# A change to a kernel

A Trainium2 kernel in Tile. Each change is traced through the code before it is run; then its result is given, and at the end why.

## The inputs

The reference program's inputs, by name, type and shape:

~~~text
x: float32 [32, 512, 128]
adj: float32 [32, 512, 512]
L0_gnn_W: float32 [128, 128]
L0_gnn_b: float32 [128]
L1_gnn_W_in: float32 [128, 128]
L1_gnn_b_in: float32 [128]
L1_gnn_W_out: float32 [128, 128]
L1_gnn_b_out: float32 [128]
L1_gnn_W_node: float32 [128, 128]
L1_gnn_b_node: float32 [128]
L1_gnn_W_upd: float32 [128, 384]
L1_gnn_b_upd: float32 [128]
L2_gnn_ws0: float32 [128, 128]
L2_gnn_bs0: float32 [128]
L2_gnn_wd0: float32 [128, 128]
L2_gnn_bd0: float32 [128]
L2_gnn_wn0: float32 [128, 128]
L2_gnn_bn0: float32 [128]
L2_gnn_wu0: float32 [384, 128]
L2_gnn_bu0: float32 [128]
L2_gnn_ws1: float32 [128, 128]
L2_gnn_bs1: float32 [128]
L2_gnn_wd1: float32 [128, 128]
L2_gnn_bd1: float32 [128]
L2_gnn_wn1: float32 [128, 128]
L2_gnn_bn1: float32 [128]
L2_gnn_wu1: float32 [384, 128]
L2_gnn_bu1: float32 [128]
L2_gnn_ws2: float32 [256, 128]
L2_gnn_bs2: float32 [128]
L2_gnn_wd2: float32 [256, 128]
L2_gnn_bd2: float32 [128]
L2_gnn_wn2: float32 [256, 128]
L2_gnn_bn2: float32 [128]
L2_gnn_wu2: float32 [384, 128]
L2_gnn_bu2: float32 [128]
L2_gnn_ws3: float32 [384, 128]
L2_gnn_bs3: float32 [128]
L2_gnn_wd3: float32 [384, 128]
L2_gnn_bd3: float32 [128]
L2_gnn_wn3: float32 [384, 128]
L2_gnn_bn3: float32 [128]
L2_gnn_wu3: float32 [384, 128]
L2_gnn_bu3: float32 [128]
L3_gnn_W_msg: float32 [128, 128]
L3_gnn_b_msg: float32 [128]
L3_gnn_W_ih: float32 [384, 128]
L3_gnn_b_ih: float32 [384]
L3_gnn_W_hh: float32 [384, 128]
L3_gnn_b_hh: float32 [384]
~~~

## The kernel

This version passes the check below. Lines that stand in the diff are not repeated here, as marked.

~~~python
# ... lines 1 to 5 stand in the diff
import concourse.tile as tile
from concourse import mybir
from concourse._compat import with_exitstack
from concourse.bass_utils import run_bass_kernel_spmd
from concourse.masks import make_identity
F32 = mybir.dt.float32
AF = mybir.ActivationFunctionType
ALU = mybir.AluOpType
AX = mybir.AxisListType
P = 128
B, N, D = 32, 512, 128
NC = N // P
LN_EPS = 1e-5
# ... lines 19 to 25 stand in the diff
W_L1_UPD = W_L1_NODE + D
W_L2 = []
_at = W_L1_UPD + 3 * D
for _k in L2_CHUNKS:
    W_L2.append((_at, _at + _k * 2 * D))
    _at += _k * 3 * D
W_L3_MSG = _at
W_L3_IH = W_L3_MSG + D
W_L3_HH = W_L3_IH + 3 * D
W_COLS = W_L3_HH + 3 * D
RAW_L2 = []
_at = 0
for _k in L2_CHUNKS:
# ... lines 39 to 54 stand in the diff
    brow: bass.AP,
    out: bass.AP,
):
# ... lines 58 to 361 stand in the diff
        "brow": np.ascontiguousarray(np.concatenate(line)),
    }
    nc = bacc.Bacc("TRN2", target_bir_lowering=False, num_devices=1)
    args = [nc.dram_tensor(f"in_{k}", v.shape, F32, kind="ExternalInput").ap() for k, v in arrays.items()]
    args.append(nc.dram_tensor("out", (B, N, D), F32, kind="ExternalOutput").ap())
    with tile.TileContext(nc) as tc:
        gnn_stack(tc, *args)
    r = run_bass_kernel_spmd(nc, [{f"in_{k}": v for k, v in arrays.items()}], core_ids=[0])
    return r.results[0]["out"]
~~~

## The check

Each version is built for the chip and then run in the instruction-level simulator with its race detector on. The run must end, and the outputs must be finite and agree with the reference within bounds. A version can fail by a data race, a semaphore race, a deadlock, NaN or inf, wrong values, a read of memory that it has not written, or a refusal by the build. The simulator fills memory that was never written with NaN and refuses most reads of bytes that still belong to an earlier tile. Tile gives a tile its slot at its first write; tiles of one tag take their slots in the order in which the code first writes them, while other ready work may be reordered; a deadlock over slots is found when the kernel is built.

## Change 1, to the kernel above

~~~diff
--- before.py
+++ after.py
@@ -1,5 +1,5 @@
+import heapq
 from contextlib import ExitStack
-from itertools import chain
 import numpy as np
 import concourse.bacc as bacc
 import concourse.bass as bass
@@ -19,7 +19,7 @@
 NORM_EPS = 1e-12
 L2_CHUNKS = (1, 1, 2, 3)
 LANES = 2
-LAG = 18
+PERIOD = 72.0
 W_L0 = 0
 W_L1_IO = W_L0 + D
 W_L1_NODE = W_L1_IO + 2 * D
@@ -39,16 +39,137 @@
     RAW_L2.append((_at, _at + _k * 3 * D))
     _at += (_k + 1) * 3 * D
 RAW_COLS = _at
-C_L0, C_L1_NODE, C_L1_UPD, C_L2, C_L3_IH, C_L3_HH = 0, 1, 2, 3, 19, 22
-C_COLS = 25
-R_L1_IO, R_L3_MSG = 0, 2 * D
-R_COLS = 3 * D
+C_L1_NODE, C_L2 = 0, 1
+C_COLS = C_L2 + 4 * len(L2_CHUNKS)
+R_L0, R_L1_IO, R_L1_UPD, R_L3_MSG, R_L3_G, R_L3_HRZ = (k * D for k in (0, 1, 3, 4, 5, 9))
+R_COLS = 11 * D
+class Buf:
+    def __init__(self, plan, name, tag, shape, psum=False):
+        self.plan, self.name, self.tag, self.shape, self.psum = plan, name, tag, shape, psum
+        self.uses = []
+        self.left = 0
+        self.slot = self.old = None
+        self.tile = None
+    def ap(self):
+        if self.tile is None:
+            pool, slot = (self.plan.psum, self.slot) if self.psum else (self.plan.sb, self.slot)
+            tag = f"{'bank' if self.psum else self.tag}_{slot}"
+            self.tile = pool.tile(list(self.shape), F32, name=self.name, tag=tag, bufs=1)
+        return self.tile
+class Op:
+    __slots__ = ("engine", "us", "land", "emit", "after", "next", "waits", "bufs", "batch", "tail", "index", "ready", "key")
+class Plan:
+    BANKS = 8
+    SIGNAL = {"PE": 0.2, "DVE": 0.06, "ACT": 0.06, "POOL": 0.1, "SP": 0.0, "AQ": 0.0}
+    def __init__(self, sb, psum, slots, lane_slots):
+        self.sb, self.psum, self.slots, self.lane_slots = sb, psum, slots, lane_slots
+        self.ops, self.tags = [], {}
+        self.batch = 0
+    def buf(self, tag, shape=(P, N), name=None):
+        slots = self.slots.get(tag)
+        if slots is None:
+            tag, slots = f"{tag}_{self.batch % LANES}", self.lane_slots.get(tag, 1)
+        b = Buf(self, f"{name or tag}_{self.batch}", tag, shape)
+        made = self.tags.setdefault(tag, [])
+        b.slot, b.old = len(made) % slots, made[-slots] if len(made) >= slots else None
+        made.append(b)
+        return b
+    def bank(self, name):
+        return Buf(self, f"ps_{name}_{self.batch}", "bank", (P, N), psum=True)
+    def op(self, engine, us, emit, reads=(), writes=(), land=0.0):
+        o = Op()
+        o.engine, o.us, o.land, o.emit, o.batch = engine, us, land, emit, self.batch
+        o.after, o.next, o.bufs, o.index = {}, [], [], len(self.ops)
+        for group, written in ((reads, False), (writes, True)):
+            for item in group:
+                buf, part = item if isinstance(item, tuple) else (item, None)
+                if written and buf.old is not None:
+                    for other, _, _ in buf.old.uses:
+                        o.after[other] = True
+                for other, p, w in buf.uses:
+                    if (w or written) and other is not o and (part is None or p is None or part & p):
+                        o.after[other] = True
+                buf.uses.append((o, part, written))
+                if buf not in o.bufs:
+                    o.bufs.append(buf)
+        self.ops.append(o)
+        return o
+    def order(self):
+        for o in self.ops:
+            o.waits = len(o.after)
+            for other in o.after:
+                other.next.append(o)
+            for buf in o.bufs:
+                buf.left += 1
+        for o in reversed(self.ops):
+            own = o.us + o.land + self.SIGNAL[o.engine]
+            o.tail = own + max((n.tail for n in o.next if n.batch == o.batch), default=0.0)
+            o.key = (o.batch * PERIOD - o.tail, o.index)
+        engines = {e: [] for e in self.SIGNAL}
+        free = dict.fromkeys(engines, 0.0)
+        banks = list(range(self.BANKS))
+        events = []
+        seq = 0
+        def offer(o, at):
+            nonlocal seq
+            seq += 1
+            heapq.heappush(events, (at, seq, o, "ready"))
+        for o in self.ops:
+            o.ready = 0.0
+            if not o.waits:
+                offer(o, 0.0)
+        done = []
+        while events:
+            now = events[0][0]
+            while events and events[0][0] <= now + 1e-9:
+                _, _, o, what = heapq.heappop(events)
+                if what == "ready":
+                    heapq.heappush(engines[o.engine], (o.key, o))
+                elif what == "end":
+                    for buf in o.bufs:
+                        buf.left -= 1
+                        if buf.psum and not buf.left:
+                            banks.append(buf.slot)
+            for e, queue in engines.items():
+                if free[e] > now + 1e-9 or not queue:
+                    continue
+                held, o = [], None
+                while queue:
+                    item = heapq.heappop(queue)
+                    new = [x for x in item[1].bufs if x.psum and x.slot is None]
+                    if len(new) > len(banks):
+                        held.append(item)
+                        continue
+                    o = item[1]
+                    for x in new:
+                        x.slot = banks.pop(0)
+                    break
+                for item in held:
+                    heapq.heappush(queue, item)
+                if o is None:
+                    continue
+                done.append(o)
+                free[e] = now + o.us
+                seq += 1
+                heapq.heappush(events, (free[e], seq, o, "free"))
+                end = now + o.us + o.land
+                seq += 1
+                heapq.heappush(events, (end + self.SIGNAL[e], seq, o, "end"))
+                for n in o.next:
+                    n.waits -= 1
+                    same = n.engine == e and e not in ("SP", "AQ")
+                    n.ready = max(n.ready, now + o.us if same else end + self.SIGNAL[e])
+                    if not n.waits:
+                        offer(n, n.ready)
+        assert len(done) == len(self.ops), "the plan does not end"
+        return done
 @with_exitstack
 def gnn_stack(
     ctx: ExitStack,
     tc: tile.TileContext,
     x: bass.AP,
     adj: bass.AP,
+    adjt: bass.AP,
     w: bass.AP,
     raw: bass.AP,
     bcol: bass.AP,
@@ -58,304 +179,338 @@
     nc = tc.nc
     const = ctx.enter_context(tc.tile_pool(name="const", bufs=1))
     sb = ctx.enter_context(tc.tile_pool(name="sb", bufs=1))
-    psum = ctx.enter_context(tc.tile_pool(name="psum", bufs=8, space=bass.MemoryType.PSUM))
-    loaded = {}
-    def load(b):
-        lane = b % LANES
-        xt = sb.tile([P, NC, D], F32, name=f"x{b}", tag=f"x_{lane}", bufs=2)
-        nc.sync.dma_start(xt, x[b].rearrange("(c p) d -> p c d", p=P))
-        a = sb.tile([P, NC, N], F32, name=f"a{b}", tag=f"a_{lane}", bufs=2)
-        nc.sync.dma_start(a, adj[b].rearrange("(c p) n -> p c n", p=P))
-        loaded[b] = xt, a
-    load(0)
+    psum = ctx.enter_context(tc.tile_pool(name="psum", bufs=1, space=bass.MemoryType.PSUM))
+    dram = ctx.enter_context(tc.tile_pool(name="dram", bufs=1, space=bass.MemoryType.DRAM))
+    slots = {"x": 3, "a": 2, "aT": 3, "m1": 2, "m2": 2, "bounce": 2, "rows": 2, "sq": 1}
+    lane_slots = {"xr": 2, "h": 1, "t": 2, "agg": 2, "f": 4, "v8": 2, "sc": 2}
+    plan = Plan(sb, psum, slots, lane_slots)
+    plan.dram = dram
     w_sb = const.tile([P, W_COLS], F32, name="w_sb")
     c_sb = const.tile([P, C_COLS], F32, name="c_sb")
     r_sb = const.tile([P, R_COLS], F32, name="r_sb")
-    nc.scalar.dma_start(c_sb, bcol)
-    first, second = W_L2[0][0], W_L3_MSG
-    nc.scalar.dma_start(w_sb[:, :first], w[:, :first])
-    nc.scalar.dma_start(r_sb, bass.AP(tensor=brow.tensor, offset=brow.offset, ap=[[0, P], [1, R_COLS]]))
-    load(1)
-    raws = []
-    for i, tag in enumerate(("m1_1", "m1_1", "a_1", "aT_1")):
-        if i == 1:
-            raws.append(raws[0])
-            continue
-        lo, hi = RAW_L2[i][0], (RAW_L2 + [(RAW_COLS, 0)])[max(i + 1, 2)][0]
-        rt = sb.tile([P, NC, N], F32, name=f"raw{i}", tag=tag, bufs=2 if tag == "a_1" else 1)
-        rt = rt.rearrange("p c n -> p (c n)")
-        nc.scalar.dma_start(rt[:, :hi - lo], raw[:, lo:hi])
-        raws.append((rt, lo))
-    nc.scalar.dma_start(w_sb[:, second:], w[:, first:])
+    rf_sb = const.tile([P, len(L2_CHUNKS) * 2 * D], F32, name="rf_sb")
+    cf_sb = const.tile([P, len(L2_CHUNKS)], F32, name="cf_sb")
     ident = const.tile([P, P], F32, name="ident")
-    make_identity(nc, ident)
-    neg_half = const.tile([P, 3 * NC], F32, name="neg_half")
-    nc.gpsimd.memset(neg_half, -0.5)
-    half_rz = const.tile([P, 2], F32, name="half_rz")
-    nc.vector.tensor_add(half_rz, c_sb[:, C_L3_IH:C_L3_IH + 2], c_sb[:, C_L3_HH:C_L3_HH + 2])
-    nc.vector.tensor_scalar_mul(half_rz, half_rz, 0.5)
+    neg_half = const.tile([P, 2 * NC], F32, name="neg_half")
     def wt(col, n=D):
         return w_sb[:, col:col + n]
-    def bc(col):
-        return c_sb[:, col:col + 1]
-    rf_sb = const.tile([P, len(L2_CHUNKS) * 2 * D], F32, name="rf_sb")
-    cf_sb = const.tile([P, len(L2_CHUNKS)], F32, name="cf_sb")
-    def fold():
+    def along(buf_ap, col, n, reps):
+        return buf_ap[:, None, col:col + n].to_broadcast([P, reps, n])
+    def t_mm(n):
+        return n * 0.00167 + 0.008
+    def t_tt(n):
+        return (n + 140) / 960
+    def t_ts(n):
+        return (n / 2 + 140) / 960
+    def t_act(n, pointers=0):
+        return 0.095 + 0.093 * pointers + n / 1200
+    def op(*args, **kwargs):
+        return plan.op(*args, **kwargs)
+    def const_buf(name, ap):
+        b = Buf(plan, name, name, None)
+        b.tile = ap
+        return b
+    W1, W2F, W3, CS, RS, RF, CF, ID, NH = (const_buf(n, t) for n, t in (
+        ("w1", w_sb), ("w2", w_sb), ("w3", w_sb), ("c_sb", c_sb), ("r_sb", r_sb), ("rf_sb", rf_sb),
+        ("cf_sb", cf_sb), ("ident", ident), ("neg_half", neg_half)))
+    def mm(ps, out_of, lhs, rhs, n, start, stop, reads, part=None):
+        op("PE", t_mm(n), lambda: nc.tensor.matmul(out_of(ps.ap()), lhs(), rhs(), start=start, stop=stop),
+           reads, [(ps, part) if part is not None else ps])
+    def setup():
+        op("POOL", 1.0, lambda: make_identity(nc, ident), [], [ID])
+        op("POOL", 0.2, lambda: nc.gpsimd.memset(neg_half, -0.5), [], [NH])
+        first = W_L2[0][0]
+        op("AQ", 0.1, lambda: nc.scalar.dma_start(c_sb, bcol), [], [CS], land=2.5)
+        op("AQ", 0.1, lambda: nc.scalar.dma_start(w_sb[:, :first], w[:, :first]), [], [W1], land=5)
+        op("AQ", 0.1, lambda: nc.scalar.dma_start(
+            r_sb, bass.AP(tensor=brow.tensor, offset=brow.offset, ap=[[0, P], [1, R_COLS]])), [], [RS], land=8)
+        op("DVE", 0.4, lambda: nc.vector.tensor_add(r_sb[:, R_L3_G:R_L3_G + 2 * D], r_sb[:, R_L3_G:R_L3_G + 2 * D],
+                                                    r_sb[:, R_L3_HRZ:R_L3_HRZ + 2 * D]), [RS], [RS])
+        raws = []
+        for i, tag in ((0, "m1"), (2, "aT"), (3, "m2")):
+            lo, hi = RAW_L2[i][0], RAW_L2[i + 1][0] if i == 2 else RAW_COLS if i == 3 else RAW_L2[2][0]
+            buf = plan.buf(tag, (P, NC, N), name=f"raw{i}")
+            op("AQ", 0.1, lambda buf=buf, lo=lo, hi=hi: nc.scalar.dma_start(
+                buf.ap().rearrange("p c n -> p (c n)")[:, :hi - lo], raw[:, lo:hi]), [], [buf], land=10)
+            raws += [(buf, lo)] * (2 if i == 0 else 1)
+        op("AQ", 0.1, lambda: nc.scalar.dma_start(w_sb[:, W_L3_MSG:], w[:, first:]), [], [W3], land=8)
         def block(i, col):
-            rt, lo = raws[i]
-            return rt[:, col - lo:col - lo + D]
+            buf, lo = raws[i]
+            return buf.ap().rearrange("p c n -> p (c n)")[:, col - lo:col - lo + D]
         for i, (k, (proj, upd)) in enumerate(zip(L2_CHUNKS, RAW_L2, strict=True)):
             part = [0, 2] * k + [1] * k
+            buf = raws[i][0]
             for lo in range(0, 3 * k, NC):
                 n = min(NC, 3 * k - lo)
-                ps = psum.tile([P, N], F32, name=f"ps_fold{i}_{lo}", tag="ps")
+                ps = plan.bank(f"fold{i}_{lo}")
                 for j in range(n):
-                    nc.tensor.matmul(ps[:, j * D:(j + 1) * D], block(i, proj + (lo + j) * D),
-                                     block(i, upd + part[lo + j] * D), start=True, stop=True)
-                nc.vector.tensor_copy(w_sb[:, W_L2[i][0] + lo * D:W_L2[i][0] + (lo + n) * D], ps[:, :n * D])
-            ps = psum.tile([P, N], F32, name=f"ps_foldb{i}", tag="ps")
+                    mm(ps, lambda t, j=j: t[:, j * D:(j + 1) * D],
+                       lambda i=i, c=proj + (lo + j) * D: block(i, c),
+                       lambda i=i, c=upd + part[lo + j] * D: block(i, c), D, True, True, [buf])
+                at = W_L2[i][0] + lo * D
+                op("DVE", t_tt(n * D), lambda ps=ps, n=n, at=at: nc.vector.tensor_copy(
+                    w_sb[:, at:at + n * D], ps.ap()[:, :n * D]), [ps], [W2F])
+            ps = plan.bank(f"foldb{i}")
+            c0 = C_L2 + 4 * i
             for j in range(2):
-                nc.tensor.matmul(ps[:, j * D:(j + 1) * D], c_sb[:, C_L2 + 4 * i + j:C_L2 + 4 * i + j + 1].to_broadcast([P, P]),
-                                 block(i, upd + 2 * j * D), start=True, stop=True)
-            nc.tensor.matmul(ps[:, 2 * D:2 * D + 1], block(i, upd + D), c_sb[:, C_L2 + 4 * i + 2:C_L2 + 4 * i + 3],
-                             start=True, stop=True)
-            nc.vector.tensor_copy(rf_sb[:, i * 2 * D:(i + 1) * 2 * D], ps[:, :2 * D])
-            nc.vector.tensor_add(cf_sb[:, i:i + 1], ps[:, 2 * D:2 * D + 1], c_sb[:, C_L2 + 4 * i + 3:C_L2 + 4 * i + 4])
+                mm(ps, lambda t, j=j: t[:, j * D:(j + 1) * D],
+                   lambda c=c0 + j: c_sb[:, c:c + 1].to_broadcast([P, P]),
+                   lambda i=i, c=upd + 2 * j * D: block(i, c), D, True, True, [buf, CS])
+            if i < 3:
+                mm(ps, lambda t: t[:, 2 * D:2 * D + 1], lambda i=i, c=upd + D: block(i, c),
+                   lambda c=c0 + 2: c_sb[:, c:c + 1], 1, True, True, [buf, CS])
+                op("DVE", 0.2, lambda ps=ps, i=i, c=c0 + 3: nc.vector.tensor_add(
+                    cf_sb[:, i:i + 1], ps.ap()[:, 2 * D:2 * D + 1], c_sb[:, c:c + 1]), [ps, CS], [CF])
+            else:
+                mm(ps, lambda t: t[:, 2 * D:2 * D + 1], lambda i=i, c=upd + D: block(i, c),
+                   lambda c=c0 + 2: c_sb[:, c:c + 1], 1, True, True, [buf, CS])
+                op("DVE", 0.2, lambda ps=ps, i=i, c=c0 + 3: nc.vector.tensor_add(
+                    cf_sb[:, i:i + 1], ps.ap()[:, 2 * D:2 * D + 1], c_sb[:, c:c + 1]), [ps, CS], [CF])
+            op("DVE", t_tt(2 * D), lambda ps=ps, i=i: nc.vector.tensor_copy(
+                rf_sb[:, i * 2 * D:(i + 1) * 2 * D], ps.ap()[:, :2 * D]), [ps], [RF])
     def program(b):
-        lane = b % LANES
-        def t(name, shape=(P, N), bufs=1):
-            return sb.tile(list(shape), F32, name=f"{name}_{b}", tag=f"{name}_{lane}", bufs=bufs)
-        def bank(name):
-            return psum.tile([P, N], F32, name=f"ps_{name}_{b}", tag="ps")
-        def inv_sqrt(dst, src, n):
-            nc.gpsimd.tensor_tensor(dst, src, neg_half[:, :n], op=ALU.pow)
-        xt, a = loaded.pop(b)
-        if b + LANES < B:
-            load(b + LANES)
-        def normed(xin):
-            st = t("bn", (P, NC, nc.vector.BN_STATS_DIM), 2)
-            mv = t("mv", (P, NC, nc.vector.BN_AGGR_DIM), 2)
-            for c in range(NC):
-                nc.vector.bn_stats(st[:, c, :], xin[:, c, :])
-            for c in range(NC):
-                nc.vector.bn_aggr(mv[:, c, :], st[:, c, :])
-            rs = t("rs", (P, 2, NC), 2)
-            nc.vector.tensor_scalar_add(rs[:, 0, :], mv[:, :, 1], LN_EPS)
-            inv_sqrt(rs[:, 1, :], rs[:, 0, :], NC)
-            xh = t("xh", (P, NC, D))
-            for c in range(NC):
-                nc.vector.tensor_scalar(xh[:, c, :], xin[:, c, :], mv[:, c, 0:1], rs[:, 1, c:c + 1],
-                                        op0=ALU.subtract, op1=ALU.mult)
-            return xh
-        def transposed(src):
-            ps = bank("t")
-            for c in range(NC):
-                nc.tensor.transpose(ps[:, c * P:(c + 1) * P], src[:, c * P:(c + 1) * P], ident)
-            return ps
-        def hidden_t(xin, tag):
-            xh = normed(xin)
-            yield
-            ps = transposed(xh.rearrange("p c d -> p (c d)"))
-            hT = t(tag)
-            nc.scalar.activation(hT, ps, AF.Relu)
+        plan.batch = b
+        def buf(tag, shape=(P, N), name=None):
+            return plan.buf(tag, shape, name)
+        def flat(t):
+            return t.ap().rearrange("p c d -> p (c d)")
+        rows_shape = (P, NC, D)
+        xt, a, aT = buf("x", rows_shape), buf("a", (P, NC, N)), buf("aT", (P, NC, N))
+        op("SP", 0.1, lambda: nc.sync.dma_start(xt.ap(), x[b].rearrange("(c p) d -> p c d", p=P)), [], [xt], land=2.8)
+        op("SP", 0.1, lambda: nc.sync.dma_start(a.ap(), adj[b].rearrange("(c p) n -> p c n", p=P)), [], [a], land=5.3)
+        op("SP", 0.1, lambda: nc.sync.dma_start(aT.ap(), adjt[b].rearrange("(c p) n -> p c n", p=P)), [], [aT], land=5.3)
+        def moments(xin, v8):
+            st, mv = buf("bn", (P, NC, nc.vector.BN_STATS_DIM)), buf("mv", (P, NC, nc.vector.BN_AGGR_DIM))
+            for c in range(NC):
+                op("DVE", 0.22, lambda c=c: nc.vector.bn_stats(st.ap()[:, c, :], xin.ap()[:, c, :]), [xin], [(st, {c})])
+            for c in range(NC):
+                op("DVE", 0.09, lambda c=c: nc.vector.bn_aggr(mv.ap()[:, c, :], st.ap()[:, c, :]), [(st, {c})], [(mv, {c})])
+            op("DVE", 0.16, lambda: nc.vector.tensor_scalar_add(v8.ap()[:, 0:NC], mv.ap()[:, :, 1], LN_EPS), [mv], [(v8, {0})])
+            return mv
+        def normed(xin, out_tag, extra=None):
+            v8 = buf("v8", (P, 2 * NC))
+            n = NC
+            mv = moments(xin, v8)
+            if extra:
+                extra(v8)
+                n = 2 * NC
+            inv = buf("sc", (P, 3 * NC))
+            op("POOL", 0.35 + 0.17 * n, lambda: nc.gpsimd.tensor_tensor(inv.ap()[:, :n], v8.ap()[:, :n], neg_half[:, :n], op=ALU.pow),
+               [v8, NH], [(inv, {0})])
+            at = 0
+            if extra:
+                at = 2 * NC
+                op("DVE", 0.16, lambda: nc.vector.tensor_mul(inv.ap()[:, at:at + NC], inv.ap()[:, 0:NC], inv.ap()[:, NC:2 * NC]),
+                   [(inv, {0})], [(inv, {1})])
+            nb = buf("nb", (P, NC))
+            op("DVE", 0.16, lambda: nc.vector.scalar_tensor_tensor(nb.ap(), mv.ap()[:, :, 0], -1.0, inv.ap()[:, at:at + NC],
+                                                                   op0=ALU.mult, op1=ALU.mult), [mv, inv], [nb])
+            h = buf(out_tag, rows_shape)
+            for c in range(NC):
+                op("ACT", t_act(D, 2), lambda c=c: nc.scalar.activation(
+                    h.ap()[:, c, :], xin.ap()[:, c, :], AF.Relu, bias=nb.ap()[:, c:c + 1],
+                    scale=inv.ap()[:, at + c:at + c + 1]), [xin, nb, inv], [(h, {c})])
+            return h, inv
+        def transposed(h, tag, name=None):
+            ps = plan.bank("t")
+            for c in range(NC):
+                op("PE", 0.11, lambda c=c: nc.tensor.transpose(ps.ap()[:, c * P:(c + 1) * P], h.ap()[:, c, :], ident),
+                   [(h, {c}), ID], [(ps, {c})])
+            hT = buf(tag, name=name)
+            op("ACT", t_act(N), lambda: nc.scalar.copy(hT.ap(), ps.ap()), [ps], [hT])
             return hT
-        def residual(xin, yT, last=False):
-            ps = transposed(yT)
-            xo = t("x_out" if last else "x_res", (P, NC, D), 1 if last else 2)
-            nc.vector.tensor_add(xo.rearrange("p c d -> p (c d)"), xin.rearrange("p c d -> p (c d)"), ps)
-            return xo
-        def linear_t(ps, weights, rhs):
-            for k, (wk, rk) in enumerate(zip(weights, rhs, strict=True)):
-                nc.tensor.matmul(ps, wk, rk, start=(k == 0), stop=(k == len(rhs) - 1))
-        def aggregate(ps, feats, m, start=True, stop=True):
-            for c in range(NC):
-                nc.tensor.matmul(ps, feats[:, c, :], m[:, c, :], start=(start and c == 0),
-                                 stop=(stop and c == NC - 1))
-        def paired_rows(tag, nodes, wcols, bias):
-            sd = t(tag, (P, NC, 2 * D))
+        def aggregate(ps, feats, lo, m, start=True, stop=True):
+            for c in range(NC):
+                mm(ps, lambda t: t, lambda c=c: feats.ap()[:, c, lo:lo + D], lambda c=c: m.ap()[:, c, :], N,
+                   start and c == 0, stop and c == NC - 1, [(feats, {c}), m])
+        def linear_t(ps, cols, rhs, wbuf, start=True, stop=True):
+            for k, (col, r) in enumerate(zip(cols, rhs, strict=True)):
+                mm(ps, lambda t: t, lambda col=col: wt(col), lambda r=r: r.ap(), N, start and k == 0,
+                   stop and k == len(rhs) - 1, [r, wbuf])
+        def linear_rows(ps, cols, lhs, wbuf):
+            for c in range(NC):
+                for k, (col, m) in enumerate(zip(cols, lhs, strict=True)):
+                    mm(ps, lambda t, c=c: t[:, c * D:(c + 1) * D], lambda m=m, c=c: m.ap()[:, c * P:(c + 1) * P],
+                       lambda col=col: wt(col), D, k == 0, k == len(lhs) - 1, [m, wbuf])
+        def paired_rows(nodes, wcols, wbuf, bias, bbuf, col):
+            sd = buf("sd", (P, NC, 2 * D))
             for h in range(NC // 2):
-                ps = bank("sd")
+                ps = plan.bank("sd")
                 for j in range(2):
                     c = 2 * h + j
                     for k, nk in enumerate(nodes):
-                        nc.tensor.matmul(ps[:, j * 2 * D:(j + 1) * 2 * D], nk[:, c * P:(c + 1) * P],
-                                         wt(wcols + k * 2 * D, 2 * D), start=(k == 0),
-                                         stop=(k == len(nodes) - 1))
-                nc.vector.tensor_add(sd[:, 2 * h:2 * h + 2, :], ps.rearrange("p (j v) -> p j v", j=2),
-                                     bias[:, None, :].to_broadcast([P, 2, 2 * D]))
+                        mm(ps, lambda t, j=j: t[:, j * 2 * D:(j + 1) * 2 * D],
+                           lambda nk=nk, c=c: nk.ap()[:, c * P:(c + 1) * P],
+                           lambda k=k: wt(wcols + k * 2 * D, 2 * D), 2 * D, k == 0, k == len(nodes) - 1, [nk, wbuf])
+                op("DVE", t_tt(N), lambda ps=ps, h=h: nc.vector.tensor_add(
+                    sd.ap()[:, 2 * h:2 * h + 2, :], ps.ap().rearrange("p (j v) -> p j v", j=2),
+                    along(bias, col, 2 * D, 2)), [ps, bbuf], [(sd, {2 * h, 2 * h + 1})])
             return sd
-        def elu_tail(dst, z, m, e):
-            nc.scalar.activation(e, m, AF.Exp)
-            nc.vector.scalar_tensor_tensor(dst, e, -1.0, z, op0=ALU.add, op1=ALU.max)
-        stat = t("stat", (P, 3 * NC), 2)
-        nc.vector.tensor_reduce(stat[:, 0:NC], a, AX.X, ALU.add)
-        xh = normed(xt)
-        yield
-        aT = t("aT", (P, NC, N))
-        for j in range(NC):
-            ps = bank("aT")
-            for i in range(NC):
-                nc.tensor.transpose(ps[:, i * P:(i + 1) * P], a[:, i, j * P:(j + 1) * P], ident)
-            (nc.vector.tensor_copy if j % 2 else nc.scalar.copy)(aT[:, j, :], ps)
-        sq = t("z")
+        def tt(dst, fn, n, reads, engine="DVE"):
+            op(engine, t_tt(n), fn, reads, [dst])
+        def degree(v8):
+            stat = buf("stat", (P, NC))
+            op("DVE", 2.2, lambda: nc.vector.tensor_reduce(stat.ap(), a.ap(), AX.X, ALU.add), [a], [stat])
+            op("DVE", 0.16, lambda: nc.vector.tensor_scalar_add(v8.ap()[:, NC:], stat.ap(), 1.0), [stat], [(v8, {1})])
+        hr, inv0 = normed(xt, "h", degree)
+        psh = plan.bank("agg")
+        aggregate(psh, hr, 0, aT, stop=False)
         for c in range(NC):
-            nc.scalar.activation(sq, a[:, c, :], AF.Square, accum_out=stat[:, NC + c:NC + c + 1])
+            mm(psh, lambda t, c=c: t[:, c * P:(c + 1) * P], lambda c=c: hr.ap()[:, c, :], lambda: ident, P, False, c == NC - 1,
+               [(hr, {c}), ID])
+        agg = buf("agg")
+        op("ACT", t_act(N), lambda: nc.scalar.copy(agg.ap(), psh.ap()), [psh], [agg])
+        ps0 = plan.bank("lin")
+        linear_rows(ps0, [W_L0], [agg], W1)
+        z, y = buf("t"), buf("t")
         for c in range(NC):
-            nc.scalar.activation(sq, aT[:, c, :], AF.Square, accum_out=stat[:, 2 * NC + c:2 * NC + c + 1])
-        clear = t("clear", (P, 3 * NC), 2)
-        nc.vector.tensor_scalar_add(clear[:, :NC], stat[:, :NC], 1.0)
-        nc.vector.tensor_scalar_max(clear[:, NC:], stat[:, NC:], NORM_EPS * NORM_EPS)
-        inv = t("inv", (P, 3 * NC), 2)
-        inv_sqrt(inv, clear, 3 * NC)
-        yield
-        rows = t("rows", (P, 3, N))
-        for s in range(3):
-            ps = bank("rows")
-            for c in range(NC):
-                k = s * NC + c
-                nc.tensor.transpose(ps[:, c * P:(c + 1) * P], inv[:, k:k + 1].to_broadcast([P, P]), ident)
-            nc.scalar.copy(rows[:, s, :], ps)
-        yield
-        hr = t("hr", (P, NC, D))
+            op("DVE", 0.28, lambda c=c: nc.vector.scalar_tensor_tensor(
+                z.ap()[:, c * D:(c + 1) * D], ps0.ap()[:, c * D:(c + 1) * D], inv0.ap()[:, NC + c:NC + c + 1],
+                r_sb[:, R_L0:R_L0 + D], op0=ALU.mult, op1=ALU.add), [ps0, inv0, RS], [(z, {c})])
+        tt(y, lambda: nc.vector.scalar_tensor_tensor(y.ap(), z.ap(), 0.01, z.ap(), op0=ALU.mult, op1=ALU.max), N, [z])
+        x1 = buf("xr", rows_shape)
+        tt(x1, lambda: nc.vector.tensor_add(flat(x1), flat(xt), y.ap()), N, [xt, y])
+        h1, _ = normed(x1, "h")
+        h1T = transposed(h1, "hT")
+        io = paired_rows([h1T], W_L1_IO, W1, r_sb, RS, R_L1_IO)
+        psn = plan.bank("node")
+        linear_t(psn, [W_L1_NODE], [h1T], W1)
+        zn, en, node = buf("t"), buf("t"), buf("node")
+        op("ACT", t_act(N, 1), lambda: nc.scalar.activation(en.ap(), psn.ap(), AF.Exp, bias=c_sb[:, C_L1_NODE:C_L1_NODE + 1]), [psn, CS], [en])
+        op("ACT", t_act(N, 1), lambda: nc.scalar.activation(zn.ap(), psn.ap(), AF.Identity, bias=c_sb[:, C_L1_NODE:C_L1_NODE + 1]), [psn, CS], [zn])
+        op("DVE", t_ts(N), lambda: nc.vector.tensor_scalar(en.ap(), en.ap(), 1.0, -1.0, op0=ALU.min, op1=ALU.add), [en], [en])
+        tt(node, lambda: nc.vector.tensor_max(node.ap(), zn.ap(), en.ap()), N, [zn, en])
+        rep = buf("big", (P, NC, 2 * D), name="rep")
+        for h in range(2):
+            s, part = slice(2 * h, 2 * h + 2), {2 * h, 2 * h + 1}
+            op("ACT", t_act(N), lambda s=s: nc.scalar.activation(rep.ap()[:, s, :], io.ap()[:, s, :], AF.Exp), [(io, part)], [(rep, part)])
+            op("DVE", t_ts(N), lambda s=s: nc.vector.tensor_scalar(rep.ap()[:, s, :], rep.ap()[:, s, :], 1.0, -1.0, op0=ALU.min, op1=ALU.add),
+               [(rep, part)], [(rep, part)])
+            op("DVE", t_tt(N), lambda s=s: nc.vector.tensor_max(rep.ap()[:, s, :], rep.ap()[:, s, :], io.ap()[:, s, :]),
+               [(rep, part), (io, part)], [(rep, part)])
+        psi = plan.bank("agg")
+        aggregate(psi, rep, 0, aT)
+        agg_in = buf("agg")
+        op("ACT", t_act(N), lambda: nc.scalar.copy(agg_in.ap(), psi.ap()), [psi], [agg_in])
+        pso = plan.bank("agg")
+        aggregate(pso, rep, D, a)
+        agg_out = buf("agg")
+        op("ACT", t_act(N), lambda: nc.scalar.copy(agg_out.ap(), pso.ap()), [pso], [agg_out])
+        psu = plan.bank("upd")
+        linear_rows(psu, [W_L1_UPD, W_L1_UPD + D, W_L1_UPD + 2 * D], [agg_in, node, agg_out], W1)
+        u1, y1 = buf("t"), buf("t")
+        tt(u1, lambda: nc.vector.tensor_add(u1.ap().rearrange("p (c v) -> p c v", c=NC), psu.ap().rearrange("p (c v) -> p c v", c=NC),
+                                            along(r_sb, R_L1_UPD, D, NC)), N, [psu, RS])
+        op("ACT", t_act(N), lambda: nc.scalar.activation(y1.ap(), u1.ap(), AF.Tanh), [u1], [y1])
+        x2 = buf("xr", rows_shape)
+        tt(x2, lambda: nc.vector.tensor_add(flat(x2), flat(x1), y1.ap()), N, [x1, y1])
+        stat = buf("stat2", (P, 2 * NC))
+        sq = buf("sq")
         for c in range(NC):
-            nc.vector.tensor_scalar(hr[:, c, :], xh[:, c, :], 0.0, inv[:, c:c + 1], op0=ALU.max, op1=ALU.mult)
-        ps = bank("agg")
-        aggregate(ps, hr, aT, stop=False)
+            for s, m in ((0, a), (1, aT)):
+                op("ACT", 0.72, lambda c=c, s=s, m=m: nc.scalar.activation(
+                    sq.ap(), m.ap()[:, c, :], AF.Square, accum_out=stat.ap()[:, s * NC + c:s * NC + c + 1]), [m], [sq, (stat, {s * NC + c})])
+        inv = buf("inv", (P, 2 * NC))
+        op("DVE", 0.16, lambda: nc.vector.tensor_scalar_max(stat.ap(), stat.ap(), NORM_EPS * NORM_EPS), [stat], [stat])
+        op("POOL", 1.7, lambda: nc.gpsimd.tensor_tensor(inv.ap(), stat.ap(), neg_half, op=ALU.pow), [stat, NH], [inv])
+        bounce, rows = buf("bounce", (2 * NC, P)), buf("rows", (P, 2, N))
+        def bounced():
+            bounce.tile = dram.tile([2 * NC, P], F32, name=f"bounce_{b}", tag=f"bounce_{bounce.slot}", bufs=1)
+            nc.sync.dma_start(bounce.tile.rearrange("k p -> p k"), inv.ap())
+        def spread():
+            d = bounce.tile
+            nc.sync.dma_start(rows.ap().rearrange("p s n -> p (s n)"),
+                              bass.AP(tensor=d.tensor, offset=d.offset, ap=[[0, P], [1, 2 * N]]))
+        op("SP", 0.1, bounced, [inv], [bounce], land=4)
+        op("SP", 0.1, spread, [bounce], [rows], land=4)
+        m1, m2 = buf("m1", (P, NC, N)), buf("m2", (P, NC, N))
+        for s, (m, of) in enumerate(((m1, aT), (m2, a))):
+            for c in range(NC):
+                op("DVE", t_tt(N), lambda m=m, of=of, c=c, s=s: nc.vector.tensor_mul(m.ap()[:, c, :], of.ap()[:, c, :], rows.ap()[:, s, :]),
+                   [of, rows], [(m, {c})])
+        h2, _ = normed(x2, "h")
+        f0 = transposed(h2, "f", "f0")
+        f, stashed = [f0], [f0]
+        for i, (wsd, wn) in enumerate(W_L2):
+            sd = paired_rows(f, wsd, W2F, rf_sb, RF, i * 2 * D)
+            ps = plan.bank("agg")
+            linear_t(ps, [wn + k * D for k in range(len(f))], f, W2F, stop=False)
+            for m, lo in ((m1, 0), (m2, D)):
+                for c in range(NC):
+                    mm(ps, lambda t: t, lambda c=c, lo=lo, sd=sd: sd.ap()[:, c, lo:lo + D], lambda c=c, m=m: m.ap()[:, c, :], N,
+                       False, lo > 0 and c == NC - 1, [(sd, {c}), (m, {c})])
+            f_new = buf("f", name=f"f{i + 1}")
+            op("ACT", t_act(N, 1), lambda ps=ps, i=i, f_new=f_new: nc.scalar.activation(f_new.ap(), ps.ap(), AF.Tanh, bias=cf_sb[:, i:i + 1]),
+               [ps, CF], [f_new])
+            stashed.append(f_new)
+            f = {0: [f_new], 1: [f_new, stashed[1]], 2: [f_new, stashed[1], stashed[0]], 3: [f_new]}[i]
+        pst = plan.bank("t")
         for c in range(NC):
-            nc.tensor.matmul(ps[:, c * P:(c + 1) * P], hr[:, c, :], ident, start=False, stop=(c == NC - 1))
-        agg = t("agg_a", bufs=2)
-        nc.vector.tensor_mul(agg, ps, rows[:, 0, :])
-        yield
-        ps = bank("lin")
-        linear_t(ps, [wt(W_L0)], [agg])
-        z = t("z")
-        nc.scalar.activation(z, ps, AF.Identity, bias=bc(C_L0))
-        yT = t("yT", bufs=2)
-        nc.vector.scalar_tensor_tensor(yT, z, 0.01, z, op0=ALU.mult, op1=ALU.max)
-        yield
-        xr = residual(xt, yT)
-        yield
-        hT = yield from hidden_t(xr, "hT")
-        yield
-        io = paired_rows("sd", [hT], W_L1_IO, r_sb[:, R_L1_IO:R_L1_IO + 2 * D])
-        ps = bank("node")
-        linear_t(ps, [wt(W_L1_NODE)], [hT])
-        zn, mn, en, node = t("zn"), t("mn"), t("en"), t("self")
-        nc.scalar.activation(zn, ps, AF.Identity, bias=bc(C_L1_NODE))
-        nc.vector.tensor_scalar_min(mn, zn, 0.0)
-        elu_tail(node, zn, mn, en)
-        rep = t("rep", (P, NC, 2 * D))
-        nc.vector.tensor_scalar_min(rep, io, 0.0)
-        elu_tail(rep, io, rep, rep)
-        yield
-        ps = bank("agg")
-        aggregate(ps, rep[:, :, :D], aT)
-        agg_in = t("agg_a", bufs=2)
-        nc.scalar.copy(agg_in, ps)
-        ps = bank("agg")
-        aggregate(ps, rep[:, :, D:], a)
-        agg_out = t("agg_b")
-        nc.vector.tensor_copy(agg_out, ps)
-        yield
-        ps = bank("upd")
-        linear_t(ps, [wt(W_L1_UPD + k * D) for k in range(3)], [agg_in, node, agg_out])
-        yT = t("yT", bufs=2)
-        nc.scalar.activation(yT, ps, AF.Tanh, bias=bc(C_L1_UPD))
-        yield
-        xr = residual(xr, yT)
-        yield
-        if b == 0:
-            fold()
-        m1 = t("m1", (P, NC, N))
-        for m, raw_m, s in ((m1, aT, 1), (a, a, 2)):
-            for c in range(NC):
-                nc.vector.tensor_mul(m[:, c, :], raw_m[:, c, :], rows[:, s, :])
-        nodes = yield from hidden_t(xr, "f0")
-        yield
-        stashed = [nodes]
-        f = [nodes]
-        for i, (wsd, wn) in enumerate(W_L2):
-            sd = paired_rows("sd", f, wsd, rf_sb[:, i * 2 * D:(i + 1) * 2 * D])
-            ps = bank("agg")
-            for k, fk in enumerate(f):
-                nc.tensor.matmul(ps, wt(wn + k * D), fk, start=(k == 0), stop=False)
-            yield
-            aggregate(ps, sd[:, :, :D], m1, start=False, stop=False)
-            aggregate(ps, sd[:, :, D:], a, start=False)
-            y = t("yT", bufs=2) if i == 3 else t(f"f{i + 1}")
-            nc.scalar.activation(y, ps, AF.Tanh, bias=cf_sb[:, i:i + 1])
-            yield
-            stashed.append(y)
-            f = {0: [y], 1: [y, stashed[1]], 2: [y, stashed[1], stashed[0]], 3: [y]}[i]
-        xr = residual(xr, f[0])
-        yield
-        hT = yield from hidden_t(xr, "hT")
-        yield
-        ps = bank("msg")
+            op("PE", 0.11, lambda c=c: nc.tensor.transpose(pst.ap()[:, c * P:(c + 1) * P], f[0].ap()[:, c * P:(c + 1) * P], ident),
+               [f[0], ID], [(pst, {c})])
+        x3 = buf("xr", rows_shape)
+        tt(x3, lambda: nc.vector.tensor_add(flat(x3), flat(x2), pst.ap()), N, [x2, pst])
+        h3, _ = normed(x3, "h")
+        h3T = transposed(h3, "hT")
+        psm = plan.bank("msg")
+        linear_rows(psm, [W_L3_MSG], [h3T], W3)
+        msg = buf("agg", rows_shape, name="msg")
+        tt(msg, lambda: nc.vector.tensor_add(msg.ap(), psm.ap().rearrange("p (c v) -> p c v", c=NC), along(r_sb, R_L3_MSG, D, NC)),
+           N, [psm, RS])
+        psa = plan.bank("agg")
+        aggregate(psa, msg, 0, aT)
+        mT = buf("agg", name="mT")
+        op("ACT", t_act(N), lambda: nc.scalar.activation(mT.ap(), psa.ap(), AF.Tanh), [psa], [mT])
+        g = buf("big", (P, NC, 4 * D), name="g")
         for c in range(NC):
-            nc.tensor.matmul(ps[:, c * P:(c + 1) * P], hT[:, c * P:(c + 1) * P], wt(W_L3_MSG),
-                             start=True, stop=True)
-        msg = t("hr", (P, NC, D))
-        nc.vector.tensor_add(msg, ps.rearrange("p (c v) -> p c v", c=NC),
-                             r_sb[:, None, R_L3_MSG:R_L3_MSG + D].to_broadcast([P, NC, D]))
-        ps_hn = bank("hn")
-        linear_t(ps_hn, [wt(W_L3_HH + 2 * D)], [hT])
-        hn = t("zn")
-        nc.scalar.activation(hn, ps_hn, AF.Identity, bias=bc(C_L3_HH + 2))
-        yield
-        ps = bank("agg")
-        aggregate(ps, msg, aT)
-        mT = t("agg_a", bufs=2)
-        nc.scalar.activation(mT, ps, AF.Tanh)
-        yield
-        gates = []
-        for g in range(2):
-            ps = bank("gate")
-            linear_t(ps, [wt(W_L3_HH + g * D), wt(W_L3_IH + g * D)], [hT, mT])
-            tg = t(("mn", "en")[g])
-            nc.scalar.activation(tg, ps, AF.Tanh, bias=half_rz[:, g:g + 1], scale=0.5)
-            gates.append(tg)
-        ps = bank("in")
-        linear_t(ps, [wt(W_L3_IH + 2 * D)], [mT])
-        u = t("z")
-        nc.vector.scalar_tensor_tensor(u, gates[0], 1.0, hn, op0=ALU.add, op1=ALU.mult)
-        nc.vector.scalar_tensor_tensor(u, u, 0.5, ps, op0=ALU.mult, op1=ALU.add)
-        n = t("self")
-        nc.scalar.activation(n, u, AF.Tanh, bias=bc(C_L3_IH + 2))
-        dl = t("agg_b")
-        nc.vector.tensor_sub(dl, hT, n)
-        nc.vector.scalar_tensor_tensor(dl, gates[1], 1.0, dl, op0=ALU.add, op1=ALU.mult)
-        yT = t("yT", bufs=2)
-        nc.vector.scalar_tensor_tensor(yT, dl, 0.5, n, op0=ALU.mult, op1=ALU.add)
-        yield
-        xo = residual(xr, yT, last=True)
-        nc.sync.dma_start(out[b].rearrange("(c p) d -> p c d", p=P), xo)
-    lanes = [chain.from_iterable(program(b) for b in range(lane, B, LANES)) for lane in range(LANES)]
-    for _ in range(LAG):
-        next(lanes[0])
-    while lanes:
-        lanes = [r for r in lanes if next(r, "ended") != "ended"]
+            ps = plan.bank("gate")
+            blk = slice(c * P, (c + 1) * P)
+            for m, lo, n, col, start, stop in ((h3T, 3, 1, W_L3_HH + 2 * D, True, True), (h3T, 0, 2, W_L3_HH, True, False),
+                                               (mT, 0, 2, W_L3_IH, False, True), (mT, 2, 1, W_L3_IH + 2 * D, True, True)):
+                mm(ps, lambda t, lo=lo, n=n: t[:, lo * D:(lo + n) * D], lambda m=m, blk=blk: m.ap()[:, blk],
+                   lambda col=col, n=n: wt(col, n * D), n * D, start, stop, [m, W3])
+            op("DVE", t_tt(N), lambda ps=ps, c=c: nc.vector.tensor_add(g.ap()[:, c, :], ps.ap(), r_sb[:, R_L3_G:R_L3_G + 4 * D]),
+               [ps, RS], [(g, {c})])
+        for h in range(2):
+            s, part = slice(2 * h, 2 * h + 2), {2 * h, 2 * h + 1}
+            op("ACT", t_act(N), lambda s=s: nc.scalar.activation(g.ap()[:, s, :2 * D], g.ap()[:, s, :2 * D], AF.Tanh, scale=0.5),
+               [(g, part)], [(g, part)])
+        u, n = buf("t", rows_shape), buf("t", rows_shape)
+        tt(u, lambda: nc.vector.scalar_tensor_tensor(u.ap(), g.ap()[:, :, 0:D], 1.0, g.ap()[:, :, 3 * D:], op0=ALU.add, op1=ALU.mult), N, [g])
+        tt(u, lambda: nc.vector.scalar_tensor_tensor(u.ap(), u.ap(), 0.5, g.ap()[:, :, 2 * D:3 * D], op0=ALU.mult, op1=ALU.add), N, [u, g])
+        op("ACT", t_act(N), lambda: nc.scalar.activation(n.ap(), u.ap(), AF.Tanh), [u], [n])
+        dl, xo = buf("node", rows_shape, name="dl"), buf("xr", rows_shape, name="xo")
+        tt(dl, lambda: nc.vector.tensor_sub(dl.ap(), h3.ap(), n.ap()), N, [h3, n])
+        tt(dl, lambda: nc.vector.scalar_tensor_tensor(dl.ap(), g.ap()[:, :, D:2 * D], 1.0, dl.ap(), op0=ALU.add, op1=ALU.mult), N, [g, dl])
+        tt(dl, lambda: nc.vector.scalar_tensor_tensor(dl.ap(), dl.ap(), 0.5, n.ap(), op0=ALU.mult, op1=ALU.add), N, [dl, n])
+        tt(xo, lambda: nc.vector.tensor_add(xo.ap(), x3.ap(), dl.ap()), N, [x3, dl])
+        op("SP", 0.1, lambda: nc.sync.dma_start(out[b].rearrange("(c p) d -> p c d", p=P), xo.ap()), [xo], [], land=2.3)
+    setup()
+    for b in range(B):
+        program(b)
+    for o in plan.order():
+        o.emit()
 def kernel(**inputs):
     g = {k: np.asarray(v) for k, v in inputs.items()}
     def rows(m):
         return [m[k:k + P] for k in range(0, m.shape[0], P)]
     w = [g["L0_gnn_W"], g["L1_gnn_W_in"].T, g["L1_gnn_W_out"].T, g["L1_gnn_W_node"].T]
     w += rows(g["L1_gnn_W_upd"].T)
+    w += [g["L3_gnn_W_msg"].T, g["L3_gnn_W_ih"].T, g["L3_gnn_W_hh"].T]
     raw = []
     for i in range(4):
         for s, d in zip(rows(g[f"L2_gnn_ws{i}"]), rows(g[f"L2_gnn_wd{i}"])):
             raw += [s.T, d.T]
         raw += [n.T for n in rows(g[f"L2_gnn_wn{i}"])] + rows(g[f"L2_gnn_wu{i}"])
-    w += [g["L3_gnn_W_msg"].T, g["L3_gnn_W_ih"].T, g["L3_gnn_W_hh"].T]
-    cols = [g["L0_gnn_b"], g["L1_gnn_b_node"], g["L1_gnn_b_upd"]]
-    line = [g["L1_gnn_b_in"], g["L1_gnn_b_out"]]
+    cols = [g["L1_gnn_b_node"]]
     for i in range(4):
         cols += [g[f"L2_gnn_b{k}{i}"] for k in "sdnu"]
-    cols += list(g["L3_gnn_b_ih"].reshape(3, D)) + list(g["L3_gnn_b_hh"].reshape(3, D))
-    line += [g["L3_gnn_b_msg"]]
+    ih, hh = g["L3_gnn_b_ih"], g["L3_gnn_b_hh"]
+    line = [g["L0_gnn_b"], g["L1_gnn_b_in"], g["L1_gnn_b_out"], g["L1_gnn_b_upd"], g["L3_gnn_b_msg"], ih, hh[2 * D:], hh[:2 * D]]
     arrays = {
         "x": np.ascontiguousarray(g["x"]),
         "adj": np.ascontiguousarray(g["adj"]),
+        "adjt": np.ascontiguousarray(g["adj"].transpose(0, 2, 1)),
         "w": np.ascontiguousarray(np.concatenate(w, axis=1)),
         "raw": np.ascontiguousarray(np.concatenate(raw, axis=1)),
         "bcol": np.ascontiguousarray(np.stack(cols, axis=1)),
~~~

### Trace

1. Hunks in order.
- Imports: `heapq` replaces `chain`. `LAG` becomes `PERIOD`.
- Constants: `C_COLS` = 1+16 = 17. `R_*` = 0, 128, 384, 512, 640, 1152, and `R_COLS` = 1408.
- `Buf`/`Op`/`Plan`: a host-side list scheduler. It assigns SBUF slots in recording order and PSUM banks by simulated time.
- `gnn_stack`: adds `adjt`, a DRAM pool, one-buffer tags `bank_0..7` and `<tag>_<slot>`.
- `setup`: constants, raw weights in `m1`/`aT`/`m2` slots, weight folding.
- `program`: aT by DMA, row-layout outputs, norms through a DRAM bounce, GRU gates in rows.
- `kernel`: new array order and `adjt`.

2. Space. Constants: w_sb 4480×4 = 17920, r_sb 5632, rf_sb 4096, the rest about 650, so about 28300 bytes. Shared tags: x 6144, a 16384, aT 24576, m1 16384, m2 16384, rows 8192, sq 2048, so 90112. Per lane: xr 4096, h 2048, t 4096, agg 4096, f 8192, hT 2048, sd 4096, node 2048, big 8192 (the larger of rep and g), so 38912 plus about 450 of small tiles. Twice that is about 78700. The total is about 197100 against about 208 KiB usable, leaving about 15 KiB. PSUM has eight tags of one bank each.

3. Host layout. `w` is L0 128, in/out 256, node 128, upd 384 = 896, then msg, ih, hh = 896. `w_sb[:, W_L3_MSG:]` is columns 3584..4480 = 896, from `w[:, first:]` with first = 896. The line array is 128+256+128+128+384+128+256 = 1408. ih starts at 640, hn at 1024 and hrz at 1152, which is what `R_L3_G` and `R_L3_HRZ` say. The dictionary order x, adj, adjt, w, raw, bcol, brow matches the signature.

4. Raw weights. Starts are 0, 768, 1536, 2688 and the end is 4224. The three loads are 1536, 1152 and 1536 columns, inside 2048. `raws` gets two entries for i=0, then one each: four. `block` subtracts its own `lo`, unpacked from `raws[i]`. Folded weights cover 3, 3, 6 and 9 blocks, and k=3 runs lo = 0, 4, 8 with n = 4, 4, 1.

5. Can a slot be rewritten while in use? Each write adds every op in `buf.old.uses`, so all of the old buffer's uses must be recorded before the new buffer's first write. h: hr, h1, h2, h3, the last read by `dl` before the next batch. f: f0..f4 in four slots; f4 takes f0's slot, and f0 is last read in iteration i=3 before f4's activation. The next f0 goes to slot 1, whose old is f1. xr: x3 replaces x1, read by x2; xo replaces x2, read by x3. agg: agg, agg_in, agg_out, msg, mT over two slots, with agg read by `linear_rows` before agg_out is written. t: z,y, zn,en, u1,y1, u,n are each consumed before the next pair. aT: raw2 slot 0, batches 0, 1, 2 in slots 1, 2, 0, and batch 2 waits for the fold. Every old use precedes.

6. Does emission then deadlock? `done.append(o)` comes only after all predecessors were scheduled, so emission is a topological order that includes slot reuse. A bank returns at `not buf.left` on an "end" event, so all users of the old bank tile are emitted before the new tile's first write. In-order queues get no backward wait.

7. Could the plan's assertion fire with banks exhausted? Gate banks open on h3T and wait for mT: four per batch, eight for two lanes. psa also needs a bank. When batch 0's gates open, psm0 was issued ahead of them and still holds a bank. The DVE op `msg` ends, and at that one time frees psm0's bank and makes psa0 ready. The dispatch then picks the lowest key, and psa0's tail is longer than a gate's. psa0 gets the bank, mT0 follows and the gates finish. The other groups (sd, fold, upd) finish with inputs already issued, and L2's early `linear_t` bank needs only two more in turn. The plan ends.

8. PSUM bits. The Trainium skill's PSUM page says a `first_mm` clears the bits of the whole bank over the quadrants written. Gate order: hn start/stop, hrz start, irz without start, in start. All write `ps` with part None, so each is recorded after the previous one; irz adds directly after hrz and nothing starts between. A later start clears only bits, not data. `linear_rows` finishes each c group before the next. psh starts once, then the identity matmuls add by columns.

9. Late binding. `at` and `n` in `normed` hold their final, intended values: 8 and 8 with `extra`, 0 and 4 without. The final `n` in `program` is the tanh buffer, while gate lambdas bind `n=n`. `f[0]` in the pst transposes stays f4. `degree` has its own `stat`; the outer `stat` is stat2. `inv` read by `bounced` is the outer one. `v8[:, :4]` is the only part read without `extra`, so nothing unwritten is read.

10. Arithmetic of L0. Scale is rs·deg^-0.5 and bias −mean·scale; the scale is positive, so it passes through Relu. The column factor becomes a row factor `inv0[:, NC+c]` after W0, then b0. `aT` from `adjt` holds adj[n, cP+p], as the removed transposes produced. ELU is max(z, min(exp z, 1)−1), equal to z above zero and exp z − 1 below. Inputs are normalised, so an exp overflow is not indicated; the input ranges are not printed.

11. Bounce. inv [128,8] goes to DRAM [8,128] by `"k p -> p k"`; element k·128+p is inv[p,k]. `spread` reads 1024 contiguous values into each partition, so rows[s, cP+p] = inv[p, 4s+c]. s=0 is the row norms of a for m1 = aT·rows0, s=1 the norms of aT for m2 = a·rows1, the removed pairing. The strided last dimension costs descriptors; the DMA page warns of cost, not refusal.

12. Is the second DMA ordered after the first? The DMA page says two DMAs on one queue are not ordered without the completion semaphore. The read is a hand-built `bass.AP(tensor=d.tensor, offset=d.offset, ...)` on a pool tile. It names that tile's own tensor, and Tile derives dependencies from accesses to it. How that lookup works is not in the printed lines, so this stays the main residual risk.

13. Operands. POOL touches only SBUF. `z` has one PSUM tensor input, a pointer scalar and an SBUF row. ACT takes pointer bias and scale. GRU: r gates hn, u adds in, and dl = 0.5(tz+1)(h−n)+n, added to x3. `rep` and `g` share a tag sized to the larger.

14. Weighing: no certain fault. The riskiest new access is `spread` reading the bounce tile. It is closed by `d = bounce.tile` with `tensor=d.tensor`, which lets the dependency be seen. The bank reuse that could have stalled is closed by the key order. The forecast is that the version passes.

Verdict before the run: it passes the check (chance of passing: 80 in 100).

### Result

The version passed the check.

## Why change 1 passed

A near version read memory that it had not written, or went out of bounds:

~~~text
RuntimeError: Attempt to read data for psum tensor ps_gate_0_190 (id: 5) accessed memory that's potentially conflicting with
  - ps_fold1_0_0_148 (line 57, id: 2)
~~~

From that version to this one:

~~~diff
--- before.py
+++ after.py
@@ -354,11 +354,11 @@
             op("DVE", 0.16, lambda: nc.vector.tensor_scalar_add(v8.ap()[:, NC:], stat.ap(), 1.0), [stat], [(v8, {1})])
         hr, inv0 = normed(xt, "h", degree)
-        ps = plan.bank("agg")
-        aggregate(ps, hr, 0, aT, stop=False)
+        psh = plan.bank("agg")
+        aggregate(psh, hr, 0, aT, stop=False)
         for c in range(NC):
-            mm(ps, lambda t, c=c: t[:, c * P:(c + 1) * P], lambda c=c: hr.ap()[:, c, :], lambda: ident, P, False, c == NC - 1,
+            mm(psh, lambda t, c=c: t[:, c * P:(c + 1) * P], lambda c=c: hr.ap()[:, c, :], lambda: ident, P, False, c == NC - 1,
                [(hr, {c}), ID])
         agg = buf("agg")
-        op("ACT", t_act(N), lambda: nc.scalar.copy(agg.ap(), ps.ap()), [ps], [agg])
+        op("ACT", t_act(N), lambda: nc.scalar.copy(agg.ap(), psh.ap()), [psh], [agg])
         ps0 = plan.bank("lin")
         linear_rows(ps0, [W_L0], [agg], W1)
~~~

The change emits each instruction long after `program(b)` has returned, so a plain closure reads a variable's last value. That is a Python rule, visible in the code.

The L0 aggregation could most easily have broken. Its matmuls write the bank named `psh`, and its copy is `lambda: nc.scalar.copy(agg.ap(), psh.ap())` with recorded read `[psh]`. `psh` is assigned once, so recorded and emitted bank agree. The gate loop does rebind `ps` with `ps = plan.bank("gate")`, but its deferred uses are safe: the DVE lambda binds `ps=ps`, and `mm` keeps its own parameter.

In the near version that copy's closure held `ps`, while the plan recorded the "agg" bank. At emission `ps` was the last gate buffer of the batch. `ap()` then made its tile, and the first access was a read. The message names exactly this: a read of `ps_gate_0` (gate, batch 0) meeting bytes of `ps_fold1_0_0`, an earlier bank tile of the fold. The matmuls themselves were right there too, because `mm` had received the buffer as an argument. The rename moves the copy off the rebound variable.

On a chip. No chip run of this version is shown, and a pass in the simulator leaves that open.

The trace in hindsight. The forecast was right. Step 9 decided it in kind: it tests late binding for `at`, `n`, `f[0]`, `stat` and `inv`, but never the bank variable `ps`, which the gate loop rebinds and the near version read. Step 14 names `spread` as riskiest instead.

Step 7 does not show for upd that "The other groups (sd, fold, upd) finish with inputs already issued". The first `psu` matmul needs `agg_in` and the weights, while its third operand `agg_out` comes from `pso`, a separate bank; no recorded dependency makes that come first, and step 7 does not compare their keys. The pass shows that the plan ended.

Step 12 rested on how Tile tracks the hand-built DRAM pattern, which is not printed. The pass settles that doubt for the simulator only.

To carry over. When a kernel is changed to record lambdas and emit them later, check every variable a lambda reads without a default argument, PSUM buffers included, for a later rebinding in the same function, and compare it with the buffer listed as read.
